# A change to a kernel

A Trainium2 kernel in raw Bass. Each change is traced through the code before it is run; then its result is given, and at the end why.

## The inputs

From the reference program:

~~~python
kernel_name = 'mk_xattn_ffn_d2_seqx_r4_f63f3b'
~~~

The reference program's inputs, by name, type and shape:

~~~text
x: float32 [32, 128, 256]
ctx_1024: float32 [32, 128, 256]
L0_xattn_Wq: float32 [256, 256]
L0_xattn_bq: float32 [256]
L0_xattn_Wk: float32 [256, 256]
L0_xattn_bk: float32 [256]
L0_xattn_Wv: float32 [256, 256]
L0_xattn_bv: float32 [256]
L0_xattn_Wo: float32 [256, 256]
L0_xattn_bo: float32 [256]
L0_ffn_w_freq_real: float32 [256, 256]
L0_ffn_w_freq_imag: float32 [256, 256]
L0_ffn_bias: float32 [256]
L1_xattn_w_qk: float32 [256, 512]
L1_xattn_b_qk: float32 [512]
L1_xattn_w_value: float32 [256, 256]
L1_xattn_b_value: float32 [256]
L1_xattn_w_off: float32 [256, 128]
L1_xattn_b_off: float32 [128]
L1_xattn_w_attw: float32 [256, 64]
L1_xattn_b_attw: float32 [64]
L1_xattn_w_out: float32 [256, 256]
L1_xattn_b_out: float32 [256]
L1_ffn_w_gate: float32 [768, 256]
L1_ffn_w_up: float32 [768, 256]
L1_ffn_w_down: float32 [256, 768]
~~~

## The kernel

This version passes the check below. Parts that the changes do not touch are left out, as marked.

~~~python
from contextlib import ExitStack
import numpy as np
import concourse.bass as bass
from concourse import mybir
# ... lines 5 to 10 stand in the diff
AX = mybir.AxisListType
B, L, D = 32, 128, 256
H, DH = 16, 16
DC = D // 128
NP = 4
TOPK = 4
I = 768
IC = I // 128
WBLK = 32
QUAD = 4
NQ = B // QUAD
# ... lines 22 to 25 left out
SLOTS = 4
TURN = 16
PAIRS = NQ * TURN
RING = 8
SUMS = PAIRS // 2
# ... lines 31 to 36 stand in the diff
DEQ = 2 * 3 * I * D // 128 // B
def constants():
    t = np.arange(L)
    f = np.arange(L // 2)
    w = 2 * np.pi * np.outer(t, f) / L
# ... lines 42 to 90 left out
def staggered(engine, n, steps):
    lag = max(k for k, _ in steps)
    head = lag + 2 + (lag % 2)
    turns = max(0, (n - head) // 2)
    def tick(t, parity, peeled):
        for k, step in steps:
            if not peeled or 0 <= t - k < n:
                step(t - k, (parity - k) % 2)
    for t in range(head):
        tick(t, t % 2, True)
    if turns:
        with engine.Fori(0, turns) as i:
            for u in range(2):
                tick(i * 2 + (head + u), u, False)
    for t in range(head + 2 * turns, n + lag):
        tick(t, t % 2, True)
def late(b, k):
    return not isinstance(b, int) or b >= k
def by_group(engine, tick):
    last = B // GRP
# ... lines 111 to 113 left out
    with engine.Fori(2, last) as g:
# ... lines 115 to 119 left out
def by_quad(engine, step):
    for t in range(2):
        step(t, t)
    with engine.Fori(1, NQ // 2 - 1) as i:
# ... lines 124 to 127 left out
def before_last(t):
    return not isinstance(t, int) or t < NQ - 1
def lagging(g, j, lag):
    b = g * GRP + (j - lag)
    return b if not isinstance(b, int) or 0 <= b < B else None
def is_group(g):
    return not isinstance(g, int) or 0 <= g < B // GRP
def at(b, n=1):
    return bass.ds(b, n) if not isinstance(b, int) else slice(b, b + n)
def build(nc, x, ctx_in, wq, wk, wv, wo, bq, bk, bv, bo, wfr, wfi, bf, wval, bval, woff, boff,
          watt, batt, wout, bout, wgate, wup, wdown, c_big, c_four, c_small, c_sel, c_mask, c_col, out):
# ... lines 139 to 144 stand in the diff
        def sb(name, shape, dt=F32, scope=ctx):
            return scope.enter_context(nc.sbuf_tensor(name, shape, dt))
        pair = [ctx.enter_context(nc.psum_tensor(f"pair{i}", [128, 2, 512], F32)) for i in range(4)]
        bank = [pair[i // 2][:, i % 2, :] for i in range(8)]
        big = sb("big", [128, 7, 128])
# ... lines 150 to 154 left out
        half = sb("half", [128, B])
        sampling = ExitStack()
        down_a = sb("down_a", [128, 2, QUAD * L], F32, sampling)
        sampling.close()
        xn = sb("xn", [128, 2, D])
# ... lines 160 to 179 stand in the diff
        small_f = sb("small_f", [3, 2, 128])
        small = sb("small", [3, 2, 128], BF16)
        dc3, ones3 = small[:, 0, :], small[:, 1, :]
        idn16 = sb("idn16", [128, 128], BF16)
        mask = sb("mask", [QUAD * H, D + QUAD])
# ... lines 185 to 187 left out
        after0 = ExitStack()
        parts_place = ExitStack()
        parts = sb("parts", [128, GRP * H, STRIPE], BF16, parts_place)
        parts_place.close()
        vz = sb("vz", [128, 2, QUAD, D], F32, after0)
        attT = sb("attT", [128, DC, QUAD * L], F32, after0)
        after0.close()
# ... lines 195 to 199 left out
        lay0 = ExitStack()
        c_sb = sb("c_sb", [128, B, D], F32, lay0)
        split = ExitStack()
# ... lines 203 to 205 left out
        split.close()
        vhat = sb("vhat", [128, B, D], F32, lay0)
        cst = sb("cst", [128, 2, D], F32, lay0)
        fold_place = ExitStack()
        pqT = sb("pqT", [128, 2, DC, D], F32, fold_place)
        fold_place.close()
# ... lines 212 to 217 left out
        setup = ExitStack()
        wnat = sb("wnat", [128, 4, DC, D], F32, setup)
        onat = sb("onat", [128, DC, 2 * HP], F32, setup)
        setup.close()
# ... lines 222 to 230 left out
        four_place = ExitStack()
# ... lines 232 to 236 left out
        lay0.close()
        lay1 = ExitStack()
        ctx_place = ExitStack()
        rows = sb("rows", [128, NQ, SLOTS, QUAD * L], BF16, ctx_place)
        ctx_place.close()
# ... lines 242 to 247 left out
        weigh = ExitStack()
# ... lines 249 to 256 left out
        weigh.close()
        sample = ExitStack()
# ... lines 259 to 263 left out
        sample.close()
        lay1.close()
# ... lines 266 to 284 left out
            sem("xn2_ready"), sem("tr2_done"), sem("tr2_copied"), sem("mm2_done"), sem("x2_done"))
        stored = sem("stored")
        load_g, deq_step, gw_turned, gw_kept = sem("load_g"), sem("deq_step"), sem("gw_turned"), sem("gw_kept")
        xn4_done, ends_done, xq_ready, xq_turned, xq_kept = (
# ... lines 289 to 298 stand in the diff
        v63_mm, v63_kept = sem("v63_mm"), sem("v63_kept")
        wstep, logit_ready, exp_done = sem("wstep"), sem("logit_ready"), sem("exp_done")
        ccx_ready, w63_ready = sem("ccx_ready"), sem("w63_ready")
        load_sel, sel_ready = sem("load_sel"), sem("sel_ready")
# ... lines 303 to 308 left out
        attT_copied, out_mm, x3_done, vz_clear, vz_ready = (
            sem("attT_copied"), sem("out_mm"), sem("x3_done"), sem("vz_clear"), sem("vz_ready"))
        parts_clear, summed = sem("parts_clear"), sem("summed")
        def at_seq(b):
# ... lines 313 to 320 stand in the diff
        turned_parts = parts[:].rearrange("p (b n h) s -> p b n (h s)", b=GRP, n=SLOTS)
        def tile_of(n, i):
            q, c, flip, pp, a = n // 16, n // 8 % 2, n // 4 % 2, n // 2 % 2, n % 2
            r = a ^ flip
# ... lines 325 to 327 left out
        def keep_rows(engine, g, u):
            engine.wait_ge(parts_turned, g * 2 + u + 1)
            for n in range(SLOTS):
                out_rows = rows[:, at(g * 2 + u), n, :].rearrange("p o t -> p (o t)")
                if u == 0:
                    nc.scalar.activation(out_rows, bank[4 + n], ACT.Copy).then_inc(rows_kept[0], 1)
# ... lines 334 to 338 left out
        def _(sp):
            for i in range(8):
                sp.dma_start(x_sb[:, i * XL:(i + 1) * XL, :], xr[:, i * XL:(i + 1) * XL, :]).then_inc(load_x[i], 16)
            for i in range(8):
                sp.dma_start(c_sb[:, i * XL:(i + 1) * XL, :], cr[:, i * XL:(i + 1) * XL, :]).then_inc(load_ctx[i], 16)
            sp.wait_ge(bias_split, 4)
# ... lines 345 to 350 stand in the diff
                sp.dma_start(outr[:, i * 2:(i + 1) * 2, :], x_sb[:, i * 2:(i + 1) * 2, :]).then_inc(stored, 16)
            sp.wait_ge(stored, 16 * (B // 2))
        @block.gpsimd
        def _(pool):
# ... lines 355 to 361 left out
            def stage_ctx(b, s):
                if late(b, 2):
                    pool.wait_ge(ft_done, b - 1)
                nc.gpsimd.tensor_copy(cst[:, s, :], c_sb[:, at(b), :]).then_inc(ctx_staged, 1)
            def stage_pairs(first, last):
                for i in range(-(-first * 2 // XL), last * 2 // XL):
                    pool.wait_ge(load_ctx[i], 16)
                with pool.Fori(first, last) as k:
# ... lines 370 to 381 left out
            def product_b(b, s):
                if late(b, 2):
                    pool.wait_ge(inv_done, b - 1)
                nc.gpsimd.tensor_tensor(
                    ab[:, s, 1, :].rearrange("p (h d) -> p h d", h=H),
                    vhat[:, at(b), :].rearrange("p o (h d) -> p (o h) d", h=H),
                    what[:, 1, at(b * H, H)].unsqueeze(2).broadcast_to([128, H, DH]),
                    ALU.mult).then_inc(pb_done, 1)
            pool.wait_ge(what_done, 2)
            staggered(pool, B, [(0, product_b)])
            rstd_pow(2)
            rstd_pow(3)
            def stage_ctx1(b, s):
                if late(b, 2):
                    pool.wait_ge(tr3_done, b - 1)
                nc.gpsimd.tensor_copy(cst1[:, s, :], c_sb[:, at(b), :]).then_inc(ctx1_staged, 1)
            def tick_pool(g, j):
# ... lines 399 to 401 left out
                if j == 1 and is_group(g - 2):
                    pool.wait_ge(mid_done, g - 1)
                    nc.gpsimd.tensor_tensor(part_rows(2), ccx_rows, part_rows(1), ALU.subtract).then_inc(lo_done, 1)
# ... lines 405 to 413 left out
            def part_heads(q, c):
                if q:
                    pool.wait_ge(taken, (q - 1) * 8 + c * 4 + 4)
                for r in range(2):
                    def heads(a):
                        return a[:, :, c * 128:(c + 1) * 128].rearrange("p b (m r d) -> p b m r d", r=2, d=DH)[:, :, :, r, :]
                    nc.gpsimd.tensor_copy(heads(vz[:, r]), heads(v_sb[:, at(q * QUAD, QUAD), :])).then_inc(vz_ready, 1)
            def edge(q):
                if q:
                    pool.wait_ge(edge_used, 2 * q)
                nc.gpsimd.tensor_tensor(v63m[:], v63[:, at(q), :].rearrange("p o d -> p (o d)"), mask[:, 0:D], ALU.mult).then_inc(edge_ready, 1)
                nc.gpsimd.tensor_tensor(w63m[:], w63T[:, at(q), :].broadcast_to([QUAD * H, QUAD, L]),
                                        mask[:, D:].unsqueeze(2).broadcast_to([QUAD * H, QUAD, L]), ALU.mult).then_inc(edge_ready, 1)
# ... lines 427 to 444 left out
            def widen(t, s, before=0):
                if before or late(t, 2):
                    pool.wait_ge(hid_mm, (before + t - 1) * IC)
                if not before:
                    pool.wait_ge(xq_kept, (t + 1) * QUAD)
                nc.gpsimd.tensor_copy(xqs[:, s], xqT[:, :, at_tokens(t)]).then_inc(xqs_ready, 1)
            for t in range(2):
                widen(t, t)
# ... lines 453 to 466 stand in the diff
            act.dma_start(small_f[:], c_small).then_inc(load_c, 16)
            for i, w in enumerate((wq, wk, wv, wo)):
                act.dma_start(wnat[:, i], w.rearrange("(c p) d -> p c d", p=128)).then_inc(load_w, 16)
            for name, src in (("bq", bq), ("bk", bk), ("bv", bv), ("bo", bo), ("bf", bf), ("bval", bval), ("bout", bout)):
# ... lines 471 to 487 left out
            for i in range(4):
                act.wait_ge(wt_done, i + 1)
                nc.scalar.activation(wT[:, i], bank[i][:].rearrange("p (c o) -> p c o", c=DC), ACT.Copy).then_inc(wt_copied, 1)
            def copy_ft(b, s):
                act.wait_ge(ft_done, b + 1)
                if late(b, 2):
                    act.wait_ge(proj_done, b - 1)
                nc.scalar.activation(ft_sb[:, s].rearrange("p c t -> p (c t)"), bank[s][:], ACT.Copy).then_inc(ft_copied, 1)
            def copy_qv(b, s):
                act.wait_ge(proj_done, b + 1)
                if late(b, 2):
                    act.wait_ge(prod_done, b - 1)
                nc.scalar.activation(q_sb[:, s, :], bank[2 + s][:, 0:D], ACT.Copy).then_inc(q_copied, 1)
                nc.scalar.activation(vhat[:, at(b), :].rearrange("p o d -> p (o d)"), bank[4 + s][:, 0:D], ACT.Copy).then_inc(v_copied, 1)
            staggered(act, B, [(0, copy_ft), (1, copy_qv)])
            for i in range(2):
                act.wait_ge(fold_mm, i + 1)
                nc.scalar.activation(pqT[:, i], bank[4 + i][:].rearrange("p (c o) -> p c o", c=DC), ACT.Copy).then_inc(fold_copied, 1)
# ... lines 506 to 508 left out
            nc.scalar.activation(fold[:], bank[6][:].rearrange("p (c o) -> p c o", c=DC), ACT.Copy).then_inc(fold_copied, 1)
            for i in range(9):
                act.wait_ge(gw_turned, i + 1)
                nc.scalar.activation((wgT, wuT, wdT)[i // 3][:].rearrange("p c o -> p (c o)")[:, (i % 3) * 512:(i % 3 + 1) * 512],
                                     bank[6 + i % 2][:], ACT.Copy).then_inc(gw_kept, 1)
            act.wait_ge(wtr_done, 1)
            nc.scalar.activation(wcol[:], bank[1][:], ACT.Copy).then_inc(wcol_done, 1)
            for i in range(2):
                act.wait_ge(what_mm, i + 1)
                nc.scalar.activation(what[:, i, :], bank[2 + i][:], ACT.Copy).then_inc(what_done, 1)
            def copy_oT(b, s):
# ... lines 520 to 522 left out
                nc.scalar.activation(oT[:, s].rearrange("p c t -> p (c t)"), bank[4 + s][:, 0:D], ACT.Copy).then_inc(oT_copied, 1)
            staggered(act, B, [(0, copy_oT)])
            def copy_tr2(b, s):
# ... lines 526 to 528 left out
                nc.scalar.activation(tr_sb[:, s].rearrange("p c t -> p (c t)"), bank[s][:, 0:D], ACT.Copy).then_inc(tr2_copied, 1)
            staggered(act, B, [(0, copy_tr2)])
            def copy_tr3(b, s):
# ... lines 532 to 534 left out
                nc.scalar.activation(tr_sb[:, s].rearrange("p c t -> p (c t)"), bank[s][:, 0:D], ACT.Copy).then_inc(tr3_copied, 1)
                cT = bank[s][:, D:].rearrange("p (c t) -> p c t", c=DC)
                nc.scalar.activation(cdup[:, s].rearrange("p c (g j) -> p c g j", g=2),
                                     cT[:, :, JH:].unsqueeze(2).broadcast_to([128, DC, 2, JH]), ACT.Copy).then_inc(tr3_copied, 1)
                nc.scalar.activation(ctx63[:, :, at(b * H, H)], cT[:, :, JH - 1:JH].broadcast_to([128, DC, H]), ACT.Copy).then_inc(tr3_copied, 1)
            def keep_v(b, s):
                act.wait_ge(mm3_done, b + 1)
                nc.scalar.activation(v_sb[:, at(b), :].rearrange("p o d -> p (o d)"), bank[2 + s][:, 0:D], ACT.Copy).then_inc(v_kept, 1)
            act.wait_ge(load_sel, 16)
            nc.scalar.activation(sel[:], sel_f[:], ACT.Copy).then_inc(sel_ready, 1)
            act.wait_ge(sel_ready, 1)
            def tick_act(g, j):
# ... lines 547 to 552 left out
                if is_group(g - 1):
# ... lines 554 to 556 left out
                    if j == 6:
# ... lines 558 to 560 left out
                        nc.scalar.activation(part_rows(0), ccx_rows, ACT.Copy).then_inc(hi_done, 1)
                if is_group(g - 2):
                    if j == 0:
                        act.wait_ge(res_done, g - 1)
                        nc.scalar.activation(part_rows(1), ccx_rows, ACT.Copy).then_inc(mid_done, 1)
                    if j == 3:
                        keep_rows(act, g - 2, 0)
                if isinstance(g, int) and g == B // GRP and j == 4:
                    for q in range(NQ):
                        act.wait_ge(v63_mm, q + 1)
                        nc.scalar.activation(v63[:, q, :], bank[q % 2][0:QUAD * H, 0:D], ACT.Copy).then_inc(v63_kept, 1)
            by_group(act, tick_act)
            act.wait_ge(w63_turned, 1)
            for u in range(2):
                nc.scalar.activation(w63T[:].rearrange("p (g u) t -> p g u t", u=2)[:, :, u, :],
                                     bank[0][u * QUAD * H:(u + 1) * QUAD * H, :].rearrange("p (g t) -> p g t", t=L), ACT.Copy).then_inc(w63_kept, 1)
# ... lines 577 to 586 left out
            def keep_attT(q, c):
# ... lines 588 to 590 left out
                nc.scalar.activation(attT[:, c, :], bank[4 + c][:], ACT.Copy).then_inc(attT_copied, 1)
# ... lines 592 to 594 left out
            def keep_xq(b, s):
                act.wait_ge(xq_turned, b + 1)
                nc.scalar.activation(xqT[:, :, at_seq(b)], bank[s][:, 0:D].rearrange("p (c t) -> p c t", c=DC),
                                     ACT.Copy, bias=-MAGIC).then_inc(xq_kept, 1)
            def keep_gate(t):
                for oc in range(IC):
                    act.wait_ge(hid_mm, t * IC + oc + 1)
                    nc.scalar.activation(wide[:, oc, at_tokens(t)], bank[2 + oc][:], ACT.Copy).then_inc(hid_kept, 1)
            def keep_quad(t, u):
                if before_last(t):
                    for k in range(QUAD):
                        keep_xq((t + 1) * QUAD + k, k % 2)
                keep_gate(t)
# ... lines 608 to 644 stand in the diff
                nc.scalar.activation(hid[:, 2 + s], wide[:, :, at_seq(b)], ACT.Identity, scale=unit[:, 4, 3:4], bias=unit[:, 7, 0:1]).then_inc(o_round, 1)
            act.wait_ge(unit_step, 1 + 5 * 5)
            staggered(act, B, [(0, round_o)])
        @block.tensor
        def _(pe):
            mm = nc.tensor.matmul
            pe.wait_ge(load_c, 32)
            pe.wait_ge(load_w, 16 * 4)
            for i in range(4):
                for oc in range(DC):
                    for dc in range(DC):
                        last = nc.tensor.transpose(bank[i][:, dc * D + oc * 128:dc * D + oc * 128 + 128],
                                                   wnat[:, i, oc, dc * 128:(dc + 1) * 128], IDN)
# ... lines 658 to 661 left out
            def transform(b, s):
                pe.wait_ge(xn_ready, b + 1)
                pe.wait_ge(ctx_staged, b + 1)
                if late(b, 2):
                    pe.wait_ge(ft_copied, b - 1)
                for c in range(DC):
                    mm(bank[s][:, c * 128:(c + 1) * 128], xn[:, s, c * 128:(c + 1) * 128], FWD, start=True, stop=True)
                for c in range(DC):
                    last = mm(bank[s][:, D + c * 128:D + (c + 1) * 128], cst[:, s, c * 128:(c + 1) * 128], FWD,
                              start=True, stop=True)
                last.then_inc(ft_done, 1)
            def project(b, s):
                pe.wait_ge(ft_copied, b + 1)
                if late(b, 2):
                    pe.wait_ge(prod_done, b - 1)
                    pe.wait_ge(v_copied, b - 1)
                mm(bank[2 + s][:], dc3, bias3[:, BAT["bq"]:BAT["bq"] + 2 * D], start=True, stop=False)
                for i in range(2):
                    for c in range(DC):
                        mm(bank[2 + s][:, i * D:(i + 1) * D], ft_sb[:, s, i * DC + c, :], wT[:, i, c, :],
                           start=False, stop=(i == 1 and c == DC - 1))
                mm(bank[4 + s][:, 0:D], dc3, bias3[:, BAT["bv"]:BAT["bv"] + D], start=True, stop=False)
                for c in range(DC):
                    last = mm(bank[4 + s][:, 0:D], ft_sb[:, s, DC + c, :], wT[:, 2, c, :], start=False, stop=(c == DC - 1))
                last.then_inc(proj_done, 1)
            staggered(pe, B, [(0, transform), (1, project)])
            pe.wait_ge(sab_done, B)
            for k in range(4):
                mm(bank[0][:, k * L:(k + 1) * L], sab[:, 0, k * 128:(k + 1) * 128], MA, start=True, stop=False)
                last = mm(bank[0][:, k * L:(k + 1) * L], sab[:, 1, k * 128:(k + 1) * 128], MB, start=False, stop=True)
# ... lines 692 to 714 left out
            for i in range(9):
                if i >= 2:
                    pe.wait_ge(gw_kept, i - 1)
                for k in range(4):
                    w, c, oc, width = blocks[i * 4 + k]
# ... lines 720 to 727 left out
            for i, m in enumerate((FWD, SWP)):
                mm(bank[2 + i][:], m, wcol[:], start=True, stop=True).then_inc(what_mm, 1)
# ... lines 730 to 833 left out
            def down_sides(n):
                for i in range(2):
# ... lines 836 to 838 left out
                    mm(bank[6 + i], sel[g:g + 32, pp, 1, :], rows[g:g + 32, q, c * 2 + a, :], start=True, stop=True).then_inc(down_mm, 1)
            def take(k):
# ... lines 841 to 843 left out
                for tile in ([n] if k < SUMS - 2 else [n - 2, n]):
# ... lines 845 to 848 left out
                    for b in range(QUAD):
                        for i in range(2):
                            q, c, r, pp, a, m, g = tile_of(tile, i)
                            h = c * 128 + 32 * m
                            last = mm(bank[4 + c][32 * m:32 * m + 32, b * 128:(b + 1) * 128], vz[:, r, b, h:h + 32],
# ... lines 854 to 856 left out
            def project_att(q, i):
# ... lines 858 to 860 left out
                mm(bank[5][:].rearrange("p (b d) -> p b d", b=2), ones3,
                   bias3[:, BAT["bout"]:BAT["bout"] + D].unsqueeze(1).broadcast_to([3, 2, D]), start=True, stop=False)
                for b in range(2):
                    for c in range(DC):
                        last = mm(bank[5][:, b * D:(b + 1) * D], attT[:, c, (2 * i + b) * L:(2 * i + b + 1) * L], wout_sb[:, c, :],
                                  start=False, stop=(b == 1 and c == DC - 1))
                last.then_inc(out_mm, 1)
            def clear_att(q, c):
# ... lines 869 to 874 left out
                mm(bank[4 + c], v63m[:, c * 128:(c + 1) * 128], w63m[:].rearrange("p b t -> p (b t)"),
# ... lines 876 to 897 left out
            def spread_peak(n):
                pe.wait_ge(peak_col, n + 1)
                nc.tensor.transpose(bank[0][:, 0:128], unit[:, n, 0:1].broadcast_to([128, 128]), IDN).then_inc(peak_spread, 1)
            spread_peak(0)
            def turn_xq(b, s):
                pe.wait_ge(xq_ready, b + 1)
                if late(b, 2):
                    pe.wait_ge(xq_kept, b - 1)
# ... lines 906 to 941 stand in the diff
                    pe.wait_ge(y_done, b - 1)
# ... lines 943 to 949 stand in the diff
        def _(dve):
            V = nc.vector
            def moments(b):
                V.bn_stats(stats[:, at(b), :].rearrange("p o s -> p (o s)"), x_sb[:, at(b), :].rearrange("p o d -> p (o d)")).then_inc(bn_done, 1)
            def split_biases():
# ... lines 955 to 958 left out
                V.tensor_tensor(bres[:], brow[:], split3[0], ALU.subtract).then_inc(bias_split, 1)
# ... lines 960 to 962 left out
                V.tensor_tensor(split3[2], bres[:], split3[1], ALU.subtract).then_inc(bias_split, 1)
            def ln_variance(n, part):
# ... lines 965 to 970 left out
                V.tensor_tensor(r1, me, mo, ALU.subtract).then_inc(ln_step, 1)
                V.tensor_tensor(r2, ve, vo, ALU.add).then_inc(ln_step, 1)
                dve.wait_ge(ln_step, k + 2)
                V.scalar_tensor_tensor(r3, r1, 0.25, r1, ALU.mult, ALU.mult).then_inc(ln_step, 1)
                dve.wait_ge(ln_step, k + 4)
                V.scalar_tensor_tensor(r2, r2, 1.0 / D, r3, ALU.mult, ALU.add).then_inc(ln_step, 1)
                dve.wait_ge(ln_step, k + 5)
                V.tensor_scalar(r4, r2, LN_EPS, None, ALU.add).then_inc(ln_step, 1)
            def ln_finish(n):
# ... lines 980 to 983 left out
                V.scalar_tensor_tensor(nmr[:], lnt[:, 0, :], -0.5, rstd[:], ALU.mult, ALU.mult).then_inc(ln_ready, 1)
                dve.wait_ge(ln_ready, n)
            def normalise(b, s, ready):
                V.tensor_scalar(xn[:, s, :], x_sb[:, at(b), :].rearrange("p o d -> p (o d)"), rstd[:, at(b)], nmr[:, at(b)],
                                ALU.mult, ALU.add).then_inc(ready, 1)
# ... lines 989 to 998 left out
            def dequantise(b, s):
                def after(j):
                    if j or late(b, 1):
# ... lines 1002 to 1005 left out
                peaks, scale, inverse = (dsc[:, j, :] for j in range(3))
                def spread(a):
                    return a.unsqueeze(2).broadcast_to([128, DEQ // WBLK, WBLK])
                if s == 0:
# ... lines 1010 to 1012 left out
                    V.tensor_reduce(peaks, w, AX.X, ALU.max, apply_absolute_value=True).then_inc(deq_step, 1)
                    after(1)
                    V.tensor_scalar(scale, peaks, 1.0 / WMAX, 1e-12, ALU.mult, ALU.max).then_inc(deq_step, 1)
                    after(2)
                    V.reciprocal(inverse, scale).then_inc(deq_step, 1)
                    after(3)
                    V.tensor_tensor(w, w, spread(inverse), ALU.mult).then_inc(deq_step, 1)
                else:
                    after(0)
                    V.tensor_scalar(w, w, MAGIC, MAGIC, ALU.add, ALU.subtract).then_inc(deq_step, 1)
# ... lines 1023 to 1025 left out
                    V.tensor_tensor(w, w, spread(scale), ALU.mult).then_inc(deq_step, 2)
# ... lines 1027 to 1030 left out
            def products(b, s):
# ... lines 1032 to 1037 left out
                V.tensor_tensor(ab[64:128, s, 1, :], q[64:128], k[0:64], ALU.mult).then_inc(prod_done, 1)
            def head_sums(b, s):
                dve.wait_ge(prod_done, b + 1)
                V.tensor_reduce(sab[:, :, at(b * H, H)], ab[:, s].rearrange("p a (h d) -> p a h d", h=H), AX.X, ALU.add).then_inc(sab_done, 1)
# ... lines 1042 to 1051 left out
            V.tensor_tensor(w4[:], top8[:, :, 0:TOPK], top8[:, :, 0:1].broadcast_to([128, 4, TOPK]), ALU.subtract).then_inc(d4_ready, 1)
# ... lines 1053 to 1055 left out
            V.tensor_reduce(z4[:, 0, :], w4[:], AX.X, ALU.add).then_inc(dve_b, 1)
# ... lines 1057 to 1059 left out
            V.tensor_tensor(w4[:], w4[:], z4[:, 1, :].unsqueeze(2).broadcast_to([128, 4, TOPK]), ALU.mult).then_inc(dve_b, 1)
            for k in range(4):
# ... lines 1062 to 1070 left out
                V.tensor_reduce(wrow[:, k, :], hot[:].rearrange("p i t -> p t i"), AX.X, ALU.add).then_inc(wrow_done, 1)
            def product_a(b, s):
                if late(b, 2):
                    dve.wait_ge(inv_done, b - 1)
                V.tensor_tensor(ab[:, s, 0, :].rearrange("p (h d) -> p h d", h=H),
                                vhat[:, at(b), :].rearrange("p o (h d) -> p (o h) d", h=H),
                                what[:, 0, at(b * H, H)].unsqueeze(2).broadcast_to([128, H, DH]),
                                ALU.mult).then_inc(pa_done, 1)
# ... lines 1079 to 1108 left out
            def sampling_weights(g, j):
# ... lines 1110 to 1121 left out
                if j == 1:
                    dve.wait_ge(off_kept, (g + 1) * GRP)
                    after(0)
                    V.tensor_reduce(ts[:, 0, :].rearrange("p (b h) -> p b h", b=GRP), att4, AX.X, ALU.max).then_inc(wstep, 1)
# ... lines 1126 to 1128 left out
                    V.tensor_tensor(point(te[:]), att4, heads(ts[:, 0, :]), ALU.subtract).then_inc(logit_ready, 1)
                if j == 2:
                    after(2)
                    V.tensor_scalar(tx[:], tx[:], 1.0, L / 2.0, ALU.add, ALU.mult).then_inc(wstep, 1)
                    after(3)
                    V.tensor_scalar(ty[:], ty[:], 1.0, 1.0, ALU.min, ALU.add).then_inc(wstep, 1)
                if j == 3:
                    after(4)
                    V.tensor_scalar(tx[:], tx[:], 0.5, None, ALU.subtract).then_inc(wstep, 1)
                    after(5)
                    V.tensor_scalar(ty[:], ty[:], 1.0, -0.5, ALU.subtract, ALU.mult).then_inc(wstep, 1)
                    after(6)
                    V.tensor_scalar(td[:], tx[:], -1.0, JH * 1.0, ALU.mult, ALU.add).then_inc(wstep, 1)
                if j == 4:
                    dve.wait_ge(exp_done, g + 1)
                    V.tensor_reduce(ts[:, 1, :].rearrange("p (b h) -> p b h", b=GRP), point(te[:]), AX.X, ALU.add).then_inc(wstep, 1)
                    after(9)
                    V.reciprocal(ts[:, 2, :], ts[:, 1, :]).then_inc(wstep, 1)
                if j == 5:
                    after(10)
                    V.tensor_tensor(point(te[:]), point(te[:]), heads(ts[:, 2, :]), ALU.mult).then_inc(wstep, 1)
# ... lines 1150 to 1152 left out
                    V.scalar_tensor_tensor(ccx[:, :, 1, :], blocks(ty[:]), 1.0, blocks(te[:]), ALU.add, ALU.mult).then_inc(wstep, 1)
                    after(12)
                    V.tensor_tensor(ccx[:, :, 0, :], ccx[:, :, 1, :], blocks(tx[:]), ALU.mult).then_inc(ccx_ready, 1)
                if j == 6:
                    V.scalar_tensor_tensor(blocks(tc[:]), blocks(td[:]), 0.0, ccx[:, :, 1, :], ALU.max, ALU.mult).then_inc(wstep, 1)
                    after(13)
                    V.tensor_reduce(w63[:, at(g * GRP * H, GRP * H)].rearrange("p (b h) -> p b h", b=GRP), point(tc[:]), AX.X, ALU.add).then_inc(w63_ready, 1)
                if j == 7:
                    dve.wait_ge(hi_done, g + 1)
                    V.tensor_tensor(ccx_rows, ccx_rows, part_rows(0), ALU.subtract).then_inc(res_done, 1)
# ... lines 1163 to 1201 left out
            def two_ends(q, i, k):
                dve.wait_ge(x3_done, 2 * q + i + 1)
                two = q * QUAD + 2 * i
                V.tensor_reduce(ends[:, k, at(two, 2)], x_sb[:, at(two, 2), :], AX.X, (ALU.max, ALU.min)[k]).then_inc(ends_done, 1)
# ... lines 1206 to 1215 left out
            V.memset(unit[:, 5:8, :], 1.0).then_inc(unit_step, 1)
            dve.wait_ge(unit_step, 1)
            V.memset(unit[:, 7, 0:1], MAGIC)
            dve.wait_ge(ends_done, B)
            for k in range(2):
                V.tensor_tensor(lnt[:, k, :], ends[:, k, :], rstd[:], ALU.mult).then_inc(ends_done, 1)
# ... lines 1222 to 1225 left out
            V.tensor_reduce(peak[:, 0, 0:1], ends[:], AX.XY, ALU.max, apply_absolute_value=True).then_inc(ends_done, 1)
            def make_unit(n, count):
                V.tensor_reduce(unit[:, n, 0:1], peak[:, n, 0:count], AX.X, ALU.max).then_inc(peak_col, 1)
                dve.wait_ge(peak_spread, n + 1)
                V.tensor_reduce(unit[:, n, 1:2], bank[0][:, 0:128], AX.X, ALU.max).then_inc(peak_all, 1)
                dve.wait_ge(peak_all, n + 1)
                raw = unit[:, 5, n:n + 1]
                k = n * 5 + 1
                V.tensor_tensor(unit[:, n, 4:5], unit[:, n, 1:2], raw, ALU.mult).then_inc(unit_step, 1)
                dve.wait_ge(unit_step, k + 1)
                V.tensor_scalar(unit[:, n, 2:3], unit[:, n, 4:5], 1.0 / QMAX, 1e-12, ALU.mult, ALU.max).then_inc(unit_step, 1)
                dve.wait_ge(unit_step, k + 2)
                V.reciprocal(unit[:, n, 5:6], unit[:, n, 2:3]).then_inc(unit_step, 1)
                dve.wait_ge(unit_step, k + 3)
                V.tensor_tensor(unit[:, n, 3:4], unit[:, n, 5:6], raw, ALU.mult).then_inc(unit_step, 1)
                if n == 0:
                    V.tensor_copy(unit[:, 5, 1:3], unit[:, 0, 2:3].broadcast_to([128, 2])).then_inc(unit_step, 1)
                elif n == 1:
                    V.tensor_scalar(unit[:, 5, 3:4], unit[:, 1, 2:3], 1.0 / 65536, None, ALU.mult).then_inc(unit_step, 1)
                elif n == 3:
                    V.tensor_tensor(unit[:, 5, 4:5], unit[:, 3, 2:3], unit[:, 2, 2:3], ALU.mult).then_inc(unit_step, 1)
                else:
                    V.tensor_copy(unit[:, 6, n:n + 1], unit[:, n, 2:3]).then_inc(unit_step, 1)
                dve.wait_ge(unit_step, k + 5)
            dve.wait_ge(ends_done, B + 5)
            make_unit(0, 1)
            def norm4(b, s):
                if late(b, 2):
                    dve.wait_ge(xq_ready, b - 1)
                V.tensor_scalar(xn4[:, s, :], x_sb[:, at(b), :].rearrange("p o d -> p (o d)"), rstd[:, at(b)], nmr[:, at(b)],
                                ALU.mult, ALU.add).then_inc(xn4_done, 1)
            def quantise_x(b, s):
                dve.wait_ge(xn4_done, b + 1)
                if late(b, 2):
                    dve.wait_ge(xq_turned, b - 1)
                V.tensor_scalar(xn[:, s, :], xn4[:, s, :], unit[:, 0, 3:4], MAGIC, ALU.mult, ALU.add).then_inc(xq_ready, 1)
            def peak_gate(t):
                dve.wait_ge(hid_kept, (t + 1) * IC)
                V.tensor_reduce(peak[:, 1, at(t)], wide[:, :, at_tokens(t)], AX.XY, ALU.max, apply_absolute_value=True).then_inc(hid_peak, 1)
# ... lines 1265 to 1270 left out
            def peak_quad(t, u):
                if before_last(t):
                    quantise_quad(t + 1)
                if late(t, 1):
                    peak_gate(t - 1)
            quantise_quad(0)
            by_quad(dve, peak_quad)
# ... lines 1278 to 1317 stand in the diff
                    dve.wait_ge(down_out, b - 1)
                V.tensor_scalar(hid[:, s], hid[:, 2 + s], MAGIC, None, ALU.subtract).then_inc(o_whole, 1)
            def add_y(b, s):
                dve.wait_ge(down_out, b + 1)
                xb = x_sb[:, at(b), :].rearrange("p o d -> p (o d)")
                V.scalar_tensor_tensor(xb, bank[s][:, 0:D], unit[:, 4, 2:3], xb, ALU.mult, ALU.add).then_inc(y_done, 1)
            staggered(dve, B, [(0, whole_hidden), (2, add_y)])
# ... lines 1325 to 1328 left out
def kernel(**inputs):
# ... lines 1330 to 1334 left out
    for name, a in named:
        arrays[f"in_{name}_dram"] = a
        args.append(nc.dram_tensor(f"in_{name}_dram", a.shape, mybir.dt.from_np(a.dtype), kind="ExternalInput").ap())
    args.append(nc.dram_tensor("out_0_dram", (B, L, D), F32, kind="ExternalOutput").ap())
    build(nc, *args)
    return _run(nc, [arrays], core_ids=[0]).results[0]["out_0_dram"]
~~~

## The check

Each version is built for the chip and then run in the instruction-level simulator with its race detector on. The run must end, and the outputs must be finite and agree with the reference within bounds. A version can fail by a data race, a semaphore race, a deadlock, NaN or inf, wrong values, a read of memory that it has not written, or a refusal by the build. The simulator fills memory that was never written with NaN and refuses most reads of bytes that still belong to an earlier tile.

## Change 1, to the kernel above

~~~diff
--- before.py
+++ after.py
@@ -5,6 +5,7 @@
 F32 = mybir.dt.float32
 BF16 = mybir.dt.bfloat16
 I16 = mybir.dt.int16
+U16 = mybir.dt.uint16
 U32 = mybir.dt.uint32
 ALU = mybir.AluOpType
 ACT = mybir.ActivationFunctionType
@@ -31,6 +32,8 @@
 JH = L // 2
 LN_EPS = 1e-5
 LN_PARTS = (slice(0, 28), slice(28, B))
+HALVES = 2 * NQ
+UPS = 3 * NQ
 MAGIC = 1.5 * 2.0 ** 23
 QMAX = 32767.0
 WMAX = 7.0
@@ -139,6 +142,7 @@
     xr = x.rearrange("b l d -> l b d")
     cr = ctx_in.rearrange("b l d -> l b d")
     outr = out.rearrange("b l d -> l b d")
+    up_far = nc.dram_tensor("up_far", (128, NQ, IC, QUAD * L), F32, kind="Internal").ap()
     with ExitStack() as ctx:
         def sem(name):
             return ctx.enter_context(nc.semaphore(name))
@@ -160,20 +164,28 @@
         tr_sb = sb("tr_sb", [128, 2, DC, 128])
         peak = sb("peak", [128, 5, 64])
         unit = sb("unit", [128, 8, 8])
+        sq_place = ExitStack()
+        sq = sb("sq", [128, 2, IC, 256], U16, sq_place)
+        sq_place.close()
+        upq_place = ExitStack()
+        upq = sb("upq", [128, 2, IC, 256], I16, upq_place)
+        upq_place.close()
         wgT = sb("wgT", [128, DC, I])
         wuT = sb("wuT", [128, DC, I])
         wdT = sb("wdT", [128, IC, D])
         x_sb = sb("x_sb", [128, B, D])
         ffn = ExitStack()
         wide = sb("wide", [128, IC, B * L], F32, ffn)
+        up_place = ExitStack()
+        ups = sb("ups", [128, 3, IC, QUAD * L], F32, up_place)
+        g2q = sb("g2q", [128, 4, IC, 256], I16, up_place)
+        up_place.close()
         xqT = sb("xqT", [128, DC, B * L], I16, ffn)
         xqs = sb("xqs", [128, 2, DC, QUAD * L], F32, ffn)
-        sig_place = ExitStack()
-        sig = sb("sig", [128, 2, IC, 256], F32, sig_place)
-        sig_place.close()
-        up_place = ExitStack()
-        ups = sb("ups", [128, 2, IC, QUAD * L], F32, up_place)
-        up_place.close()
+        gq_place = ExitStack()
+        gq = sb("gq", [128, 4, IC, 256], I16, gq_place)
+        up_stage = sb("up_stage", [128, 3, 2, QUAD * L], F32, gq_place)
+        gq_place.close()
         hid = sb("hid", [128, 4, IC, 128], F32, ffn)
         xn4 = sb("xn4", [128, 2, D], F32, ffn)
         ffn.close()
@@ -289,10 +301,11 @@
             sem("xn4_done"), sem("ends_done"), sem("xq_ready"), sem("xq_turned"), sem("xq_kept"))
         peak_col, peak_spread, peak_all, unit_step = sem("peak_col"), sem("peak_spread"), sem("peak_all"), sem("unit_step")
         xqs_ready, hid_mm, hid_kept, hid_peak = sem("xqs_ready"), sem("hid_mm"), sem("hid_kept"), sem("hid_peak")
-        up_peak, up_round, up_whole = sem("up_peak"), sem("up_round"), sem("up_whole")
-        g_round, g_whole, sig_done, sig_round, sig_whole, g2_done, g2_peak = (
-            sem("g_round"), sem("g_whole"), sem("sig_done"), sem("sig_round"), sem("sig_whole"), sem("g2_done"), sem("g2_peak"))
-        g2_round, o_done, o_peak = sem("g2_round"), sem("o_done"), sem("o_peak")
+        up_peak, up_kept = sem("up_peak"), sem("up_kept")
+        up_stored, up_back = [sem(f"up_stored{i}") for i in range(3)], [sem(f"up_back{i}") for i in range(3)]
+        gate_whole, sig_done, sig_whole, g2_done, g2_peak = (
+            sem("gate_whole"), sem("sig_done"), sem("sig_whole"), sem("g2_done"), sem("g2_peak"))
+        up_whole, g2_whole, o_done, o_peak = sem("up_whole"), sem("g2_whole"), sem("o_done"), sem("o_peak")
         o_round, o_whole, down_out, y_done = sem("o_round"), sem("o_whole"), sem("down_out"), sem("y_done")
         ctx1_staged, xn3_ready, tr3_done, tr3_copied = sem("ctx1_staged"), sem("xn3_ready"), sem("tr3_done"), sem("tr3_copied")
         mm3_done, v_kept, off_kept = sem("mm3_done"), sem("v_kept"), sem("off_kept")
@@ -313,8 +326,10 @@
             return bass.ds(b * L, L) if not isinstance(b, int) else slice(b * L, (b + 1) * L)
         def at_tokens(t):
             return bass.ds(t * QUAD * L, QUAD * L) if not isinstance(t, int) else slice(t * QUAD * L, (t + 1) * QUAD * L)
-        def at_piece(t):
-            return bass.ds(t * 256, 256) if not isinstance(t, int) else slice(t * 256, (t + 1) * 256)
+        def gate_half(h):
+            return wide[:, :, h * 256:(h + 1) * 256]
+        def ups_before(h):
+            return range(3 * h // 2, 3 * (h + 1) // 2)
         ccx_rows = ccx[:].rearrange("p n k t -> p n (k t)")
         def part_rows(k):
             return parts[:, :, k * SIDES:(k + 1) * SIDES]
@@ -345,6 +360,18 @@
             sp.dma_start(bias3[:], bpart[:]).then_inc(bias_placed, 16)
             sp.wait_ge(wo_done, B)
             sp.dma_start(sel_f[:], c_sel).then_inc(load_sel, 16)
+            for p in range(UPS):
+                sp.wait_ge(up_kept, p + 1)
+                sp.dma_start(up_far[:, p // 3, 2 * (p % 3):2 * (p % 3) + 2, :], up_stage[:, p % 3]).then_inc(up_stored[p % 3], 16)
+            sp.wait_ge(hid_mm, 2 * NQ * IC)
+            for t in range(NQ):
+                for j in range(3):
+                    sp.wait_ge(up_stored[j], 16 * (t + 1))
+                if t == 2:
+                    sp.wait_ge(g2_done, HALVES)
+                if t >= 3:
+                    sp.wait_ge(up_whole, 2 * (t - 2))
+                sp.dma_start(ups[:, t % 3], up_far[:, t]).then_inc(up_back[t % 3], 16)
             sp.wait_ge(x3_done, 2 * NQ)
             for i in range(B // 2):
                 sp.wait_ge(y_done, (i + 1) * 2)
@@ -453,14 +480,36 @@
             with pool.Fori(1, NQ // 2) as i:
                 for u in range(2):
                     widen(i * 2 + u, u)
-            with pool.Fori(0, NQ // 2) as i:
-                for u in range(2):
-                    widen(i * 2 + u, u, NQ)
+            def whole_gate(h):
+                if h >= 4:
+                    pool.wait_ge(g2_done, h - 3)
+                nc.gpsimd.tensor_scalar(gq[:, h % 4], gate_half(h), unit[:, 1, 3:4], None, ALU.mult).then_inc(gate_whole, 1)
+            def whole_sigmoid(h):
+                pool.wait_ge(sig_done, h + 1)
+                if h >= 2:
+                    pool.wait_ge(g2_done, h - 1)
+                nc.gpsimd.tensor_scalar(sq[:, h % 2], gate_half(h), 65536.0, None, ALU.mult).then_inc(sig_whole, 1)
             for t in range(2):
-                widen(t, t, 2 * NQ)
-            with pool.Fori(1, NQ // 2) as i:
-                for u in range(2):
-                    widen(i * 2 + u, u, 2 * NQ)
+                widen(t, t, NQ)
+            pool.wait_ge(unit_step, 1 + 2 * 5)
+            whole_gate(0)
+            for h in range(HALVES):
+                if h + 1 < HALVES:
+                    whole_gate(h + 1)
+                whole_sigmoid(h)
+                if h % 2 == 1 and h // 2 + 2 < NQ:
+                    widen(h // 2 + 2, h // 2 % 2, NQ)
+            def whole_up(h):
+                t = h // 2
+                if h % 2 == 0:
+                    pool.wait_ge(up_back[t % 3], 16 * (t // 3 + 1))
+                if h >= 2:
+                    pool.wait_ge(o_done, h - 1)
+                nc.gpsimd.tensor_scalar(upq[:, h % 2], ups[:, t % 3, :, h % 2 * 256:(h % 2 + 1) * 256], unit[:, 2, 3:4], None, ALU.mult).then_inc(up_whole, 1)
+            pool.wait_ge(g2_done, HALVES)
+            pool.wait_ge(unit_step, 1 + 3 * 5)
+            for h in range(HALVES):
+                whole_up(h)
         @block.scalar
         def _(act):
             act.dma_start(big[:], c_big).then_inc(load_c, 16)
@@ -608,37 +657,28 @@
             for k in range(QUAD):
                 keep_xq(k, k % 2)
             by_quad(act, keep_quad)
-            def round_gate(t, s):
-                g = wide[:, :, at_piece(t)]
-                nc.scalar.activation(g, g, ACT.Identity, scale=unit[:, 1, 3:4], bias=unit[:, 7, 0:1]).then_inc(g_round, 1)
-            def whole_gate(t, s):
-                act.wait_ge(g_round, t + 1)
-                g = wide[:, :, at_piece(t)]
-                nc.scalar.activation(g, g, ACT.Copy, bias=-MAGIC).then_inc(g_whole, 1)
-            def sigmoid(t, s):
-                act.wait_ge(g_whole, t + 1)
-                if late(t, 2):
-                    act.wait_ge(g2_done, t - 1)
-                nc.scalar.activation(sig[:, s], wide[:, :, at_piece(t)], ACT.Sigmoid, scale=unit[:, 1, 2:3]).then_inc(sig_done, 1)
-            def round_sigmoid(t, s):
-                act.wait_ge(sig_done, t + 1)
-                nc.scalar.activation(sig[:, s], sig[:, s], ACT.Copy, scale=65536.0, bias=MAGIC).then_inc(sig_round, 1)
+            def keep_up(p):
+                act.wait_ge(hid_mm, NQ * IC + 2 * p + 2)
+                if p >= 3:
+                    act.wait_ge(up_stored[p % 3], 16 * (p // 3))
+                nc.scalar.activation(up_stage[:, p % 3], pair[1 + p % 3][:], ACT.Copy).then_inc(up_kept, 1)
+            def sigmoid(h):
+                act.wait_ge(gate_whole, h + 1)
+                nc.scalar.activation(gate_half(h), gq[:, h % 4], ACT.Sigmoid, scale=unit[:, 1, 2:3]).then_inc(sig_done, 1)
             act.wait_ge(unit_step, 1 + 2 * 5)
-            staggered(act, 2 * NQ, [(0, round_gate), (2, whole_gate), (5, round_sigmoid), (4, sigmoid)])
-            def round_up(t, s):
-                if late(t, 2):
-                    act.wait_ge(o_done, t - 1)
-                for oc in range(IC):
-                    act.wait_ge(hid_mm, (2 * NQ + t) * IC + oc + 1)
-                    nc.scalar.activation(ups[:, s, oc, :], bank[2 + oc][:], ACT.Identity,
-                                         scale=unit[:, 2, 3:4], bias=unit[:, 7, 0:1]).then_inc(up_round, 1)
-            def round_g2(t, s):
-                if isinstance(t, int) and t == 0:
-                    act.wait_ge(unit_step, 1 + 4 * 5)
-                g = wide[:, :, at_tokens(t)]
-                nc.scalar.activation(g, g, ACT.Identity, scale=unit[:, 3, 3:4], bias=unit[:, 7, 0:1]).then_inc(g2_round, 1)
-            act.wait_ge(unit_step, 1 + 3 * 5)
-            staggered(act, NQ, [(0, round_up), (0, round_g2)])
+            for h in range(HALVES):
+                for p in ups_before(h):
+                    keep_up(p)
+                sigmoid(h)
+            def whole_g2(h):
+                if h >= 4:
+                    act.wait_ge(o_done, h - 3)
+                nc.scalar.activation(g2q[:, h % 4], gate_half(h), ACT.Copy, scale=unit[:, 3, 3:4]).then_inc(g2_whole, 1)
+            for j in range(3):
+                act.wait_ge(up_stored[j], 16 * NQ)
+            act.wait_ge(unit_step, 1 + 4 * 5)
+            for h in range(HALVES):
+                whole_g2(h)
             def round_o(b, s):
                 if late(b, 2):
                     act.wait_ge(o_whole, b - 1)
@@ -906,36 +946,42 @@
                 for c in range(DC):
                     last = nc.tensor.transpose(bank[s][:, c * 128:(c + 1) * 128], xn[:, s, c * 128:(c + 1) * 128], IDN)
                 last.then_inc(xq_turned, 1)
-            def hidden(t, s, w, before, freed):
-                pe.wait_ge(xqs_ready, before + t + 1)
+            def hidden(t, s):
+                pe.wait_ge(xqs_ready, t + 1)
                 for oc in range(IC):
-                    if oc == 3 and isinstance(t, int) and t == 0 and before == NQ:
-                        pe.wait_ge(xq_kept, B)
-                        spread_peak(1)
                     if late(t, 1):
-                        pe.wait_ge(freed, (t - 1) * IC + oc + 1)
+                        pe.wait_ge(hid_kept, (t - 1) * IC + oc + 1)
                     for c in range(DC):
-                        last = mm(bank[2 + oc][:], w[:, c, oc * 128:(oc + 1) * 128], xqs[:, s, c, :], start=(c == 0), stop=(c == DC - 1))
+                        last = mm(bank[2 + oc][:], wgT[:, c, oc * 128:(oc + 1) * 128], xqs[:, s, c, :], start=(c == 0), stop=(c == DC - 1))
                     last.then_inc(hid_mm, 1)
             def gate_quad(t, u):
                 if before_last(t):
                     for k in range(QUAD):
                         turn_xq((t + 1) * QUAD + k, k % 2)
-                hidden(t, u, wgT, 0, hid_kept)
+                hidden(t, u)
             for k in range(QUAD):
                 turn_xq(k, k % 2)
             by_quad(pe, gate_quad)
-            for k, freed, last_freed in ((1, up_peak, hid_kept), (2, up_round, up_peak)):
-                pe.wait_ge(last_freed, NQ * IC)
-                if k == 2:
-                    spread_peak(2)
-                for t in range(2):
-                    hidden(t, t, wuT, k * NQ, freed)
-                    if k == 2 and t == 0:
-                        spread_peak(3)
-                with pe.Fori(1, NQ // 2) as i:
-                    for u in range(2):
-                        hidden(i * 2 + u, u, wuT, k * NQ, freed)
+            def up_pair(p):
+                t, j = p // 3, p % 3
+                if j == 0:
+                    pe.wait_ge(xqs_ready, NQ + t + 1)
+                if t:
+                    pe.wait_ge(up_peak, p - 2)
+                    pe.wait_ge(up_kept, p - 2)
+                else:
+                    pe.wait_ge(hid_kept, (NQ - 1) * IC + 2 * j + 2)
+                for oc in (2 * j, 2 * j + 1):
+                    for c in range(DC):
+                        last = mm(bank[2 + oc], wuT[:, c, oc * 128:(oc + 1) * 128], xqs[:, t % 2, c, :], start=(c == 0), stop=(c == DC - 1))
+                    last.then_inc(hid_mm, 1)
+            for p in range(UPS):
+                if p == 2:
+                    pe.wait_ge(xq_kept, B)
+                    spread_peak(1)
+                up_pair(p)
+            spread_peak(2)
+            spread_peak(3)
             def down_product(b, s):
                 pe.wait_ge(o_whole, b + 1)
                 if late(b, 2):
@@ -943,7 +989,8 @@
                 for ic in range(IC):
                     last = mm(bank[s][:, 0:D], hid[:, s, ic, :], wdT[:, ic, :], start=(ic == 0), stop=(ic == IC - 1))
                 last.then_inc(down_out, 1)
-            pe.wait_ge(up_round, NQ * IC)
+            pe.wait_ge(up_peak, UPS)
+            pe.wait_ge(up_kept, UPS)
             spread_peak(4)
             staggered(pe, B, [(0, down_product)])
         @block.vector
@@ -1278,40 +1325,40 @@
             peak_gate(NQ - 1)
             dve.wait_ge(hid_peak, NQ)
             make_unit(1, NQ)
-            def peak_up(t, s):
-                for j in range(IC // 2):
-                    dve.wait_ge(hid_mm, NQ * IC + t * (IC // 2) + j + 1)
-                    V.tensor_reduce(peak[:, 2, at(t * (IC // 2) + j)], bank[2 + s * (IC // 2) + j][:], AX.X, ALU.max,
-                                    apply_absolute_value=True).then_inc(up_peak, 1)
-            def whole_sigmoid(t, s):
-                dve.wait_ge(sig_round, t + 1)
-                V.tensor_scalar(sig[:, s], sig[:, s], MAGIC, 65535.0, ALU.subtract, ALU.min).then_inc(sig_whole, 1)
-            def gated(t, s):
-                dve.wait_ge(sig_whole, t + 1)
-                g = wide[:, :, at_piece(t)]
-                V.scalar_tensor_tensor(g, sig[:, s], 0.0, g, ALU.max, ALU.mult).then_inc(g2_done, 1)
-            def peak_gated(t, s):
-                dve.wait_ge(g2_done, t + 1)
-                V.tensor_reduce(peak[:, 3, at(t)], wide[:, :, at_piece(t)], AX.XY, ALU.max, apply_absolute_value=True).then_inc(g2_peak, 1)
-            staggered(dve, 2 * NQ, [(0, peak_up), (1, gated), (0, whole_sigmoid), (2, peak_gated)])
-            dve.wait_ge(up_peak, NQ * IC)
-            make_unit(2, NQ * IC)
-            dve.wait_ge(g2_peak, 2 * NQ)
-            make_unit(3, 2 * NQ)
-            def whole_up(t, s):
-                dve.wait_ge(up_round, (t + 1) * IC)
-                V.tensor_scalar(ups[:, s], ups[:, s], MAGIC, None, ALU.subtract).then_inc(up_whole, 1)
-            def hidden_product(t, s):
-                dve.wait_ge(up_whole, t + 1)
-                dve.wait_ge(g2_round, t + 1)
-                g = wide[:, :, at_tokens(t)]
-                V.scalar_tensor_tensor(g, g, MAGIC, ups[:, s], ALU.subtract, ALU.mult).then_inc(o_done, 1)
-            def peak_product(t, s):
-                dve.wait_ge(o_done, t + 1)
-                V.tensor_reduce(peak[:, 4, at(t)], wide[:, :, at_tokens(t)], AX.XY, ALU.max, apply_absolute_value=True).then_inc(o_peak, 1)
-            staggered(dve, NQ, [(0, whole_up), (0, hidden_product), (1, peak_product)])
-            dve.wait_ge(o_peak, NQ)
-            make_unit(4, NQ)
+            def peak_up(p):
+                dve.wait_ge(hid_mm, NQ * IC + 2 * p + 2)
+                V.tensor_reduce(peak[:, 2, p:p + 1], pair[1 + p % 3][:], AX.XY, ALU.max, apply_absolute_value=True).then_inc(up_peak, 1)
+            def gated(h):
+                dve.wait_ge(sig_whole, h + 1)
+                V.tensor_tensor(gate_half(h), sq[:, h % 2], gq[:, h % 4], ALU.mult).then_inc(g2_done, 1)
+            def peak_gated(h):
+                dve.wait_ge(g2_done, h + 1)
+                V.tensor_reduce(peak[:, 3, h:h + 1], gate_half(h), AX.XY, ALU.max, apply_absolute_value=True).then_inc(g2_peak, 1)
+            for h in range(HALVES):
+                for p in ups_before(h):
+                    peak_up(p)
+                gated(h)
+                if h:
+                    peak_gated(h - 1)
+            dve.wait_ge(up_peak, UPS)
+            make_unit(2, UPS)
+            peak_gated(HALVES - 1)
+            dve.wait_ge(g2_peak, HALVES)
+            make_unit(3, HALVES)
+            def hidden_product(h):
+                dve.wait_ge(up_whole, h + 1)
+                dve.wait_ge(g2_whole, h + 1)
+                V.tensor_tensor(gate_half(h), upq[:, h % 2], g2q[:, h % 4], ALU.mult).then_inc(o_done, 1)
+            def peak_product(h):
+                dve.wait_ge(o_done, h + 1)
+                V.tensor_reduce(peak[:, 4, h:h + 1], gate_half(h), AX.XY, ALU.max, apply_absolute_value=True).then_inc(o_peak, 1)
+            for h in range(HALVES):
+                hidden_product(h)
+                if h:
+                    peak_product(h - 1)
+            peak_product(HALVES - 1)
+            dve.wait_ge(o_peak, HALVES)
+            make_unit(4, HALVES)
             def whole_hidden(b, s):
                 dve.wait_ge(o_round, b + 1)
                 if late(b, 2):
~~~

### Trace

1. The diff, hunk by hunk.
- Header: `U16`, `HALVES` = 16, `UPS` = 24, and an internal DRAM tensor `up_far`.
- SBUF: `sq` and `upq` share the address of `wgT`. `ups` (3 slots) and `g2q` sit under `xqT`, `xqs`, `gq` and `up_stage`. `gq` and `up_stage` share bytes with `hid` and `xn4`.
- Semaphores: the rounding ones but `o_round` go. `up_kept`, `up_stored[3]`, `up_back[3]`, `gate_whole` and `g2_whole` arrive.
- SP: 24 stores to `up_far`, then 8 loads back.
- Pool: `whole_gate`, `whole_sigmoid`, `widen` once for the up product, `whole_up`.
- ACT: `keep_up` from `pair[1 + p % 3]`, `sigmoid`, `whole_g2`.
- PE: one up pass by `up_pair` instead of two.
- DVE: `peak_up` from `pair[1 + p % 3]`, `gated`, `hidden_product` and the peaks.

2. Space, in bytes per partition past `wide`. `xqT` is 0 to 16384, `xqs` to 24576, `gq` to 36864, `up_stage` to 49152. `ups` is 3·6·512·4 = 36864, and `g2q` runs 36864 to 49152. Formerly `sig` ended at 36864 and `ups` (24576 bytes) ended at 49152 or below. The peak does not grow past the old layout. `sq` is 2·6·256·2 = 6144, and `wgT` is 2·768·4 = 6144, so `wuT` is untouched.

3. Can `sq` overwrite `wgT` while it is needed? `whole_sigmoid(0)` follows `unit_step` 11, which follows all of `hid_kept`, so the gate matmuls are finished. `upq` replaces `sq` after `pool.wait_ge(g2_done, HALVES)`, when the last `gated` read is complete. Both close.

4. Up counts. The gate gives 48 on `hid_mm`, and each `up_pair` gives two, since `last.then_inc(hid_mm, 1)` is inside the `oc` loop. p=0 reaches 50, p=12 reaches 74, p=23 reaches 96. Readers wait for `NQ * IC + 2 * p + 2`: 50, 74, 96. SP waits for 96. At p=3 PE waits for `up_peak` and `up_kept` of 1, so pair 1 is free. At t=0 it waits for `hid_kept` 44, 46, 48, which frees banks 2 to 7 in order.

5. Is the new chain a cycle? Pool widens t=0 (`hid_mm` 42) and t=1 (48), then starts `whole_gate(0)` after `unit_step` 11. That needs `spread_peak(1)`, issued before `up_pair(2)`. Pairs 0 and 1 need only gate completions, so PE reaches it. ACT at h=0 keeps p=0, at h=1 p=1,2, at h=2 p=3. Pair 3 uses `widen(1)`, and pair 6, needed at h=4, uses `widen(2)`, issued after h=1 with `hid_mm` 54. The last, t=7, is issued after h=11 and needed at h=14. No cycle.

6. Slots. `gq` has four: `whole_gate(4)` waits for `g2_done` 1, and `gated(0)` follows `sigmoid(0)` through `sig_whole`, so both readers are done. `sq` has two: h=2 waits for `g2_done` 1. `upq` waits for `o_done` h-1 and `g2q` for h-3. `gate_half(h)` goes Pool read, ACT write, Pool read, DVE write, each under a count. `whole_g2` begins only at `unit_step` 21, after every peak read. These close.

7. DRAM round trip. Do two DMAs in flight share a semaphore? Store p+3 needs `up_kept` p+4, and `keep_up(p+3)` waits for `up_stored[p % 3]` at 16·((p+3)//3), which is the full count of store p. So only one is in flight per semaphore, as the Trainium skill's DMA page asks. Load t waits for all three at 16(t+1). Load 3 waits for `up_whole` 2, so slot 0 has been read and `up_back[0]` has been met. Load 2 lands on `gq` bytes after `g2_done` 16. `g2q` lands on `up_stage` bytes after all three reach 128. `hid` comes after `unit_step` 26, past the last `whole_up` read. All closed.

8. Operands. Pool touches only SBUF: `wide`, `gq`, `sq`, `ups`, `upq`, `unit`, and `xqT` and `xqs` in `widen`. The ACT read of a two-bank pair is allowed, since the skill says one instruction may read several banks on trn2. Dropping the MAGIC rounding and the 65535 clamp relies on the engine's conversion to 16-bit integers; how it rounds or saturates, the Trainium skill does not say. An error of one step in 32767 would be small; a sigmoid at exactly 1 stays open.

9. Now the two readers of one pair. ACT: `act.wait_ge(hid_mm, NQ * IC + 2 * p + 2)` then `nc.scalar.activation(up_stage[:, p % 3], pair[1 + p % 3][:], ...)`. DVE: `dve.wait_ge(hid_mm, NQ * IC + 2 * p + 2)` then `V.tensor_reduce(peak[:, 2, p:p + 1], pair[1 + p % 3][:], ...)`. Does anything order them? For p=0 both wait for 50. `keep_up` does not wait for `up_peak`, and `peak_up` does not wait for `up_kept`. PE waits for both, but only before it refills the pair and, at the end, before `spread_peak(4)`. At p=1 and p=12 the same holds, with 52 and 74.

10. Could earlier waits separate them in practice? Before p=0 ACT waits for `unit_step` 11, which DVE's `make_unit(1)` raises and then itself waits for, so both arrive together. Pairs 0 and 1 were computed before that, so `hid_mm` 50 is normally already met and both start at once on banks 2 and 3, all 128 partitions. Both read 1024 elements per partition, so they overlap for most of their length.

11. Is a read against a read harmless? The skill's PSUM page says any two different engines on one bank and quadrant collide, a ScalarE read with a VectorE read included, with error status and wrong reader data. The old code kept them apart: the first up pass was read by DVE alone, the second by ACT alone. Nothing printed closes this one. Whether the race detector counts two reads as a conflict is the remaining doubt; the check speaks of race detection, and memory contents alone would not show it.

12. Weighing. Counts, slots, overlays and the DRAM trip close. The fault met first is the unordered ACT and DVE read of `pair[1]` at p=0, repeated for 24 pairs. Behind it stands only the open question of integer conversion. The forecast is a PSUM bank conflict between `keep_up` and `peak_up`, held with moderate confidence because both accesses are reads.

Verdict before the run: it fails with a data race (chance of passing: 42 in 100).

### Result

The version failed with a data race.

~~~text
PsumBankConflict: PSUM bank conflict (core 0): DVE READ(pair1) and the earlier Activation READ(pair1) both use PSUM bank 2, partitions 0-31, and nothing orders them: the earlier instruction is Activation instruction #727 and engine DVE is only synchronized with Activation instructions through #726.
Prior Instruction I-2550 : ACT Activation wait:S[hid_mm]>=50 out=[dt.float32@up_stage_set:[[3072, 128], [1, 1024]]] in=[dt.float32@pair1_set:[[1024, 128], [1, 1024]], 0, 1, 0] func=ActivationFunctionType.Copy  update:S[up_kept]++1
Current Instruction I-7848 : DVE TensorReduce wait:S[hid_mm]>=50 out=[dt.float32@peak_set+128:[[320, 128], [1, 1]]] in=[dt.float32@pair1_set:[[1024, 128], [512, 2], [1, 512]]] op=AluOpType.max axis=AxisListType.XY apply_absolute_value=True  update:S[up_peak]++1
~~~

## Trying a fix

Step 9 found this fault: Activation #727 is `keep_up(0)`, the DVE TensorReduce is `peak_up(0)`, and both wait only for `hid_mm` 50 before reading bank 2 of `pair1`. The repair can order the two reads; a DVE wait on `up_kept` does so for all 24 pairs.

~~~diff
--- before.py
+++ after.py
@@ -1328,4 +1328,5 @@
             def peak_up(p):
                 dve.wait_ge(hid_mm, NQ * IC + 2 * p + 2)
+                dve.wait_ge(up_kept, p + 1)
                 V.tensor_reduce(peak[:, 2, p:p + 1], pair[1 + p % 3][:], AX.XY, ALU.max, apply_absolute_value=True).then_inc(up_peak, 1)
             def gated(h):
~~~

`up_kept` p+1 means that the copy of pair p is complete, and PE refills the pair only after `up_peak` too, so ACT cannot return early. No cycle arises: `keep_up(p)` needs only reductions of pair p-3 and `gated` results of earlier halves. The other counts and overlays still close. The remaining risk is the conversion to 16-bit integers, which may round or saturate differently from the old MAGIC steps. A pass is likelier than not. Chance of passing: 80 in 100.

The patched version passed the check.

The run confirms the added wait in the simulator; the patched version was not run on a chip. The patch cures the fault and gives up the overlap of the two reads of one pair. `act.wait_ge(up_peak, p + 1)` in `keep_up` would be another place. The forecast's "`keep_up(p)` needs only reductions" is false: from p=3 it also waits for `up_stored[p % 3]`. The 16-bit conversions passed only within the check's bounds.

## Why change 1 failed

The deciding rule is on the Trainium skill's PSUM page: two engines on one bank and quadrant collide, reads against reads included. Before the change, the first up pass was read by DVE alone and the second by ACT alone.

A chip would be harmed where the reads overlap: the page gives `PSUM_COLLISION`, status 1004 and mostly wrong reader data. This kernel on a chip: not run.

The trace in hindsight. Step 9 decided it by setting the two waits side by side and finding no count between the readers. Step 10 added that pairs 0 and 1 are computed before `unit_step` 11, so both readers can be ready together. The doubt in step 11, whether the detector counts two reads, is settled by the message.

Step 8 left integer rounding and saturation open. The patched version keeps those conversions and passed, so they stay within the check's bounds in the simulator. The same pass shows that the `hid_mm`, `gq`, `sq` and `up_far` orderings of steps 4 to 7 meet the check.

To carry over. When a change merges two passes over PSUM so that ScalarE and VectorE both read the same bank and quadrant, look for a wait, or a chain of waits, between the two readers, because a shared wait on the matmul orders neither against the other and two reads collide too.
